# A change to a kernel

A Trainium2 kernel in raw Bass. Each change is traced through the code before it is run; then its result is given, and at the end why.

## The inputs

From the reference program:

~~~python
kernel_name = 'mk_gnn_resnorm_d1_gnn_r64_a9a081'
_drawn_inputs = setup_inputs
def setup_inputs(seed: int=0):
    np.random.seed(seed)
    _w = jnp.asarray
    def _rec_inputs():
        import jax
        import jax.numpy as jnp
        _gk = jax.random.key(seed)
        x = -0.000202 + 1 * jax.random.normal(jax.random.fold_in(_gk, 1), (100000, 64), jnp.float32)
        src = jax.random.randint(jax.random.fold_in(_gk, 2), (50000,), 0, 100000, jnp.int32)
        dst = jax.random.randint(jax.random.fold_in(_gk, 3), (50000,), 0, 100000, jnp.int32)
        _o = jnp.argsort(dst, stable=True)
        src = src[_o]
        dst = dst[_o]
        edge_attr_32 = -8.62073e-06 + 0.999901 * jax.random.normal(jax.random.fold_in(_gk, 12), (50000, 32), jnp.float32)
        return (x, src, dst, edge_attr_32)
    x, src, dst, edge_attr_32 = _rec_inputs()
    def _L0_gnn_setup():
        import jax, jax.numpy as jnp
        import numpy as np
        IN_DIM, E_DIM, OUT_DIM = (64, 32, 64)
        N_NODES, N_EDGES = (100000, 15625)
        NEG_SLOPE = 0.2
        key = jax.random.key(seed)
        ks = jax.random.split(key, 9)
        gain = float(np.sqrt(2.0))
        def xavier(k, shape):
            fan_out, fan_in = shape
            std = gain * np.sqrt(2.0 / (fan_in + fan_out))
            return jax.random.normal(k, shape, dtype=jnp.float32) * std
        nfeats = jax.random.normal(ks[0], (N_NODES, IN_DIM), dtype=jnp.float32)
        efeats = jax.random.normal(ks[1], (N_EDGES, E_DIM), dtype=jnp.float32)
        src = jax.random.randint(ks[2], (N_EDGES,), 0, N_NODES, dtype=jnp.int32)
        dst = jax.random.randint(ks[3], (N_EDGES,), 0, N_NODES, dtype=jnp.int32)
        proj_w = xavier(ks[4], (OUT_DIM, IN_DIM + E_DIM))
        attn_w = xavier(ks[5], (1, 2 * IN_DIM))
        attn_b = jnp.zeros((1,), dtype=jnp.float32)
        apply_w = xavier(ks[6], (OUT_DIM, IN_DIM + OUT_DIM))
        apply_b = jnp.zeros((OUT_DIM,), dtype=jnp.float32)
        return {'nfeats': nfeats, 'efeats': efeats, 'src': src, 'dst': dst, 'proj_w': proj_w, 'attn_w': attn_w, 'attn_b': attn_b, 'apply_w': apply_w, 'apply_b': apply_b}
    _L0_gnn_all = _L0_gnn_setup()
    _L0_gnn_in = {k: v for k, v in _L0_gnn_all.items() if k in ('proj_w', 'attn_w', 'attn_b', 'apply_w', 'apply_b')}
    del _L0_gnn_all
    return {'x': x, 'src': src, 'dst': dst, 'edge_attr_32': edge_attr_32, 'L0_gnn_proj_w': _L0_gnn_in['proj_w'], 'L0_gnn_attn_w': _L0_gnn_in['attn_w'], 'L0_gnn_attn_b': _L0_gnn_in['attn_b'], 'L0_gnn_apply_w': _L0_gnn_in['apply_w'], 'L0_gnn_apply_b': _L0_gnn_in['apply_b']}
def setup_inputs(seed=0):
    import zlib
    import numpy as np
    out = dict(_drawn_inputs(seed))
    spreads = {'L0_gnn_apply_b': (0.0, 0.1)}
    factors = {}
    for name, (base, spread) in spreads.items():
        noise = np.random.default_rng([zlib.crc32(name.encode()), seed]).standard_normal(out[name].shape)
        drawn = base * np.exp(spread * noise) if base else spread * noise
        out[name] = jnp.asarray(drawn.astype(out[name].dtype))
    for name, factor in factors.items():
        out[name] = (out[name] * factor).astype(out[name].dtype)
    return out
~~~

## The kernel

This version passes the check below. Parts that the changes do not touch are left out, as marked.

~~~python
import concourse.bass as bass
from concourse import mybir
from contextlib import ExitStack
FP32, BF16, I32 = mybir.dt.float32, mybir.dt.bfloat16, mybir.dt.int32
ALU, ACT, AX = mybir.AluOpType, mybir.ActivationFunctionType, mybir.AxisListType
P = 128
N_NODES, N_EDGES, F, FE = 100000, 50000, 64, 32
FV = F + FE
NPB = 224
PW = NPB // 2
NW = -(-N_NODES // NPB)
NQ = -(-NW // 4)
LAST_NODES = N_NODES - (NW - 1) * NPB
RING = 12
VRING = 6
NEAR = 6
NSB = -(-NQ // 4)
WC = -(-NSB * 16 // 80) * 16
NWP = 5 * WC
RE = 400
RQ = N_EDGES // RE
OT = 2
NO_NODE = 2 * N_NODES
BIG = 1.0e30
EPS = 1.0e-5
LEAK = 0.2
def gnn_kernel(nc, x, src, dst, ef, proj_w, attn_w, attn_b, apply_w, apply_b, out):
    pair_scratch = nc.dram_tensor("pair_scratch", (NWP, P), BF16, kind="Internal").ap()
    local_scratch = nc.dram_tensor("local_scratch", (NWP, P), BF16, kind="Internal").ap()
    ctx = ExitStack()
    with ctx:
        def sb(name, shape, dt=FP32):
            return ctx.enter_context(nc.sbuf_tensor(name, shape, dt))
        def sem(name):
            return ctx.enter_context(nc.semaphore(name))
        bank = [ctx.enter_context(nc.psum_tensor(f"bank{i}", [P, 512], FP32)) for i in range(8)]
# ... lines 37 to 45 left out
        part_i = sb("part_i", [P, 1], I32)
        part_f = sb("part_f", [P, 1])
        slot_i = sb("slot_i", [P, OT], I32)
        slot = sb("slot", [P, OT])
        pair_col_i = iota_i
        ones_col = sb("ones_col", [P, 1])
# ... lines 52 to 82 left out
        o_valid = sb("o_valid", [P, OT])
        start_row = sb("start_row", [1, NWP], I32)
        chunk_no = sb("chunk_no", [P, 1])
        block_no = sb("block_no", [P, 1])
        block_node = sb("block_node", [P, 1])
        last_node = sb("last_node", [P, 1])
        block_key = sb("block_key", [P, 1])
        chunk_begin = sb("chunk_begin", [P, 1])
        chunk_edge = sb("chunk_edge", [P, 1])
        chunk_node = sb("chunk_node", [P, 1])
        total_i = sb("total_i", [P, 1], I32)
        chunk_i = sb("chunk_i", [P, 2], I32)
        src_now = sb("src_now", [P, 2, 24], I32)
        v_sb = sb("v_sb", [P, VRING, 4, FV])
        x_sb = sb("x_sb", [PW, RING, 4, 2 * F])
        vt_sb = sb("vt_sb", [FV, 2, 4, P])
        xt_sb = sb("xt_sb", [P, RING, 4, PW])
        pair_b = sb("pair_b", [PW, 4, 4 * P], BF16)
        hot_t = sb("hot_t", [PW, 2, 4 * P], BF16)
        sd_rest = sb("sd_rest", [PW, 2, 8])
        sd_parts = sb("sd_parts", [PW, 2, 8, 3], BF16)
        ds_parts = sb("ds_parts", [P, 16, 6])
        dst_score = sb("dst_score", [P, 16])
        logit = sb("logit", [P, 16])
        logit_l = sb("logit_l", [P, 16])
        run_max = sb("run_max", [16, P])
        seg_max = sb("seg_max", [16, P])
        shifted = sb("shifted", [16, P])
        weight = sb("weight", [16, P])
        run_sum = sb("run_sum", [16, P])
        last_sum = sb("last_sum", [16, P])
        seg_sum = sb("seg_sum", [16, P])
        col_rcp = sb("col_rcp", [P, 16])
        alpha = sb("alpha", [P, 3, 16])
        hot = sb("hot", [P, 2, 4, PW])
        y2 = sb("y2", [P, RING, 4, 2, F + 1])
        r_sb = sb("r_sb", [PW, 4, 8, F])
        stats = sb("stats", [PW, 4, 8, 6])
        mean2 = sb("mean2", [PW, 4, 8])
# ... lines 122 to 130 left out
        def sb_early(name, shape, dt=FP32):
            return early.enter_context(nc.sbuf_tensor(name, shape, dt))
# ... lines 133 to 221 left out
        c_weight = sb("c_weight", [PW, 2, P])
        c_sum = sb("c_sum", [PW, 2])
        z_sum = sb("z_sum", [PW, 2])
        z_acc = sb("z_acc", [PW, 2, F])
        c_weight_t = sb("c_weight_t", [P, 2, PW])
        divisor = sb("divisor", [PW, 2])
        inverse = sb("inverse", [PW, 2])
        c_h = sb("c_h", [PW, 2, F])
        c_r = sb("c_r", [PW, 2, F])
        c_stats = sb("c_stats", [PW, 2, 6])
        c_moments = sb("c_moments", [PW, 2, 2])
        c_ln = sb("c_ln", [PW, 2])
        c_rstd = sb("c_rstd", [PW, 2])
        c_out = sb("c_out", [PW, 2, F])
        vt_ps = bank[0][0:FV, :].rearrange("p (w e) -> p w e", w=4)
        xt_ps = bank[1][:, 0:4 * PW].rearrange("p (w n) -> p w n", w=4)
        y_ps = bank[2][:, 0:4 * (F + 1)].rearrange("p (w f) -> p w f", w=4)
        h_ps = [bank[3], bank[4]]
        sd_ps = bank[5][0:PW, :].rearrange("p (r c) -> p r c", r=2)[:, :, 0:8]
        ds_ps = bank[6][:, 0:288].rearrange("p (r w c) -> p r w c", r=3, w=16)
        o_vt_ps = bank[0][0:FV, 0:OT * P]
        o_xt_ps = bank[0][0:F, OT * P:2 * OT * P]
        o_prod_ps = bank[1].rearrange("p (t c) -> p t c", t=OT)
        o_z_ps = bank[2][:, 0:OT * P].rearrange("p (t c) -> p t c", t=OT)
        o_key_ps = bank[5][:, 0:OT * P]
        o_logit_ps = bank[5][:, OT * P:2 * OT * P]
        across_ps = bank[7][:, 0:NWP]
        first_diag = y2[0:WC, RING - 1, :, :, :].rearrange("p w j f -> p (w j f)")[:, 0:NWP]
        across_ones = y2[0:WC, RING - 3, :, :, :].rearrange("p w j f -> p (w j f)")[:, 0:P]
        margin_diag = y2[0:WC, RING - 2, :, :, :].rearrange("p w j f -> p (w j f)")[:, 0:NWP]
        row_ps = bank[7][0:16, 0:P]
        weight_ps = bank[7][:, P:P + 16]
        sum_ps = bank[7][:, P + 16:P + 32]
        s_iota = sem("s_iota")
        s_weights = [sem(f"s_weights{i}") for i in range(11)]
        s_ds = sem("s_ds")
        s_pad = sem("s_pad")
# ... lines 259 to 288 left out
        s_hot_t = sem("s_hot_t")
        s_parts = sem("s_parts")
        s_score = sem("s_score")
        s_dst_part = sem("s_dst_part")
        s_logit = sem("s_logit")
        s_links = sem("s_links")
# ... lines 295 to 357 left out
        FIX_STEPS = 28
        def ge(eng, s, n):
            if not (isinstance(n, int) and n <= 0):
                eng.wait_ge(s, n)
        def part(eng):
            eng.sem_inc(s_parted, 1)
        def quads(eng, step, last_step):
            for q in range(last_step + 1):
                step(q, q % RING, q // RING)
        def all_stored(eng):
            for slot in range(3):
                n = len(range(slot, NQ, 3))
                extra = NW - 4 * (NQ - 1) - 1 if (NQ - 1) % 3 == slot else 0
                eng.wait_ge(s_store[slot], 16 * (n + extra + 1))
        def repair(eng, fix):
            eng.wait_ge(s_total, 1)
            total = eng.value_load(total_i[0:1, 0:1], min_val=0, max_val=2 * NW + N_EDGES // P)
            with eng.If(total > 0):
                with eng.Fori(0, total) as g:
                    fix(g)
        def is_quad(q):
            return not isinstance(q, int) or 0 <= q < NQ
        def is_pair_step(q, j):
            return j % 2 == 0 and is_quad(q - 12)
        def is_batch_step(q, j, lag):
            return (j - lag) % 4 == 3 and (not isinstance(q, int) or 3 <= q - lag < 4 * NSB)
        def slot_round(j, i, lag, ring):
            k = j - lag
            return k % ring, i * (RING // ring) + k // ring + 1
        block = ctx.enter_context(nc.Block())
        @block.sync
        def _(sp):
            def nodes(q, j):
                if isinstance(q, int) and q == NQ - 1:
                    for w in range(NW - 4 * (NQ - 1)):
                        g = 4 * q + w
                        n_here = min(NPB, N_NODES - g * NPB)
                        sp.dma_start(x_sb[0:n_here // 2, j, w, :],
                                     x[g * NPB:g * NPB + n_here, :].rearrange("(p j) f -> p (j f)", j=2)
                                     ).then_inc(s_x[j], 16)
                else:
                    sp.dma_start(x_sb[:, j, :, :],
                                 x[bass.ds(q * (4 * NPB), 4 * NPB), :].rearrange("(w p j) f -> p w (j f)", w=4, j=2)
                                 ).then_inc(s_x[j], 16)
# ... lines 402 to 406 left out
            sp.dma_start(prev_i[1:RQ, :], dst[0:(RQ - 1) * RE].rearrange("(q e) -> q e", e=RE)[:, RE - 1:RE],
                         allow_slow_non_contiguous=True).then_inc(s_weights[1], 16)
            sp.dma_start(proj_sb[:], proj_w).then_inc(s_weights[3], 16)
            sp.dma_start(a2_sb[:], apply_w[:, F:2 * F]).then_inc(s_weights[4], 16)
            sp.dma_start(a1_twice[:, 0:F], apply_w[:, 0:F]).then_inc(s_weights[5], 16)
            sp.dma_start(a1_twice[:, F:2 * F], apply_w[:, 0:F]).then_inc(s_weights[6], 16)
            sp.dma_start(edge_w[0:F, F:F + 1], attn_w[:, 0:F].rearrange("o f -> f o"),
                         allow_slow_non_contiguous=True).then_inc(s_weights[7], 16)
            sp.dma_start(attn_dst[0:F, 0:1], attn_w[:, F:2 * F].rearrange("o f -> f o"),
                         allow_slow_non_contiguous=True).then_inc(s_weights[8], 16)
            sp.dma_start(attn_dst[F:P, 1:2], attn_w[:, F:2 * F].rearrange("o f -> f o"),
                         allow_slow_non_contiguous=True).then_inc(s_weights[8], 16)
            sp.dma_start(attn_b_col[:], attn_b.unsqueeze(0).to_broadcast([P, 1])).then_inc(s_weights[9], 16)
            sp.dma_start(bias_f[:], apply_b.unsqueeze(0).to_broadcast([3, F])).then_inc(s_weights[10], 16)
            for q in range(NEAR):
                nodes(q, q)
            def features(q, j):
                if not is_quad(q):
                    return
                ge(sp, s_tr, q - VRING + 1)
                _, edges = nc.values_load_multi_w_load_instructions(
                    start_row[0:1, bass.ds(q * 4, 4)], engines=[mybir.EngineType.SP], min_val=0, max_val=N_EDGES - P,
                    skip_runtime_bounds_check_because="the row is clamped to N_EDGES - P where it is made")
                for w in range(4):
                    sp.dma_start(v_sb[:, j % VRING, w, F:FV], ef[bass.ds(edges[w], P), :]
                                 ).then_inc(s_ef[j % VRING], 16)
# ... lines 433 to 443 left out
            def load(q, j):
                if not is_quad(q):
                    return
                ge(sp, s_r, q - RING + 1)
                ge(sp, s_tr, q - RING + 1)
                if not isinstance(q, int) or q >= RING - 1:
                    nodes(q, j)
                ge(sp, s_hot_t, q - 3)
                sp.dma_start(pair_b[:, j % 4, :],
                             pair_scratch[bass.ds(q * 4, 4), :].rearrange("w e -> (w e)").unsqueeze(0)
                             .to_broadcast([PW, 4 * P])).then_inc(s_loc[j % 4], 16)
            def step(q, j, i):
# ... lines 456 to 458 left out
                if is_quad(m):
# ... lines 460 to 464 left out
                    if isinstance(m, int) and m == NQ - 1:
                        for w in range(NW - 4 * (NQ - 1)):
                            g = 4 * m + w
                            n_here = min(NPB, N_NODES - g * NPB)
                            sp.dma_start(out[g * NPB:g * NPB + n_here, :].rearrange("(p j) f -> p (j f)", j=2),
                                         out_sb[0:n_here // 2, slot, 2 * w:2 * w + 2, :]
                                         .rearrange("p c f -> p (c f)")).then_inc(s_store[slot], 16)
                    else:
                        sp.dma_start(out[bass.ds(m * (4 * NPB), 4 * NPB), :]
                                     .rearrange("(w p j) f -> p w (j f)", w=4, j=2),
                                     out_sb[:, slot, :, :].rearrange("p (w j) f -> p w (j f)", w=4)
                                     ).then_inc(s_store[slot], 16)
            load(0, 0)
            for q in range(NEAR, RING - 1):
# ... lines 479 to 482 left out
        def _(pool):
# ... lines 484 to 500 left out
            def step(q, j, i):
                if not is_quad(q):
                    return
                if j % 6 == 0:
                    pool.wait_ge(s_src, i * 2 + j // 6 + 1)
                ge(pool, s_tr, q - VRING + 1)
                part(pool)
                for w in range(4):
                    pool.indirect_dma_start(out=v_sb[:, j % VRING, w, 0:F], out_offset=None, in_=x,
                                            in_offset=bass.IndirectOffsetOnAxis(
                                                ap=src_now[:, j // 6, 4 * (j % 6) + w:4 * (j % 6) + w + 1], axis=0)
                                            ).then_inc(s_gath[j % VRING], 16)
# ... lines 513 to 542 left out
            def fix(g):
                pool.wait_ge(s_where, g + 1)
                part(pool)
                edge = pool.value_load(chunk_i[0:1, 0:1], min_val=0, max_val=N_EDGES - P)
                node = pool.value_load(chunk_i[0:1, 1:2], min_val=0, max_val=N_NODES - NPB)
                pool.dma_start(c_src[:], src[bass.ds(edge, P)].unsqueeze(1),
                               allow_slow_non_contiguous=True).then_inc(s_c_src, 16)
                pool.dma_start(c_x[:], x[bass.ds(node, NPB), :].rearrange("(p j) f -> p (j f)", j=2)
                               ).then_inc(s_c_x, 16)
                pool.dma_start(c_v[:, F:FV], ef[bass.ds(edge, P), :]).then_inc(s_c_ef, 16)
                pool.wait_ge(s_c_src, g * 16 + 16)
                part(pool)
                pool.indirect_dma_start(out=c_v[:, 0:F], out_offset=None, in_=x,
                                        in_offset=bass.IndirectOffsetOnAxis(ap=c_src[:, 0:1], axis=0)
                                        ).then_inc(s_c_gath, 16)
                pool.dma_start(c_dst_i[:], dst[bass.ds(edge, P)].unsqueeze(0).to_broadcast([PW, P])
                               ).then_inc(s_c_dst, 16)
                pool.wait_ge(s_c_out, g + 1)
                part(pool)
                all_stored(pool)
                pool.dma_start(out[bass.ds(node, NPB), :].rearrange("(p j) f -> p (j f)", j=2),
                               c_out[:].rearrange("p j f -> p (j f)")).then_inc(s_c_store, 16)
                pool.wait_ge(s_c_store, g * 16 + 16)
                part(pool)
            repair(pool, fix)
        @block.scalar
        def _(act):
            nc.scalar.preload_act_table_set("natural_log_exp_and_others")
            def step(q, j, i):
                m = q - 13
                if is_quad(q):
                    act.wait_ge(s_tr, q + 1)
                    ge(act, s_ys, q - 1)
                    nc.scalar.copy(vt_sb[:, j % 2, :, :], vt_ps)
                    ge(act, s_h, q - RING + 1)
                    nc.scalar.copy(xt_sb[:, j, :, :], xt_ps).then_inc(s_cp, 1)
                    if j % 6 == 5 and not (isinstance(q, int) and q + 7 >= NQ):
                        act.wait_ge(s_setup, 1)
                        nc.scalar.copy(src_now[:, j // 6, :], src_col[:, bass.ds((q + 7) * 4, 24)]).then_inc(s_src, 1)
                def scales():
                    t, at = i * 6 + (j - 12) // 2, (j - 12) % 4
                    act.wait_ge(s_var, t * 3 + 3)
                    nc.scalar.activation(ln_var[:, at:at + 2, :], var64[:, at:at + 2, :], ACT.Ln,
                                         bias=eps_col[0:PW, :], scale=1.0 / F).then_inc(s_ln, 1)
                    act.wait_ge(s_ln, t * 2 + 1)
                    nc.scalar.activation(rstd[:, at:at + 2, :], ln_var[:, at:at + 2, :], ACT.Exp,
                                         scale=-0.5).then_inc(s_ln, 1)
                def normalise():
                    act.wait_ge(s_shift, i * 6 + (j - 13) // 2 + 1)
                    slot, n = slot_round(j, i, 13, 3)
                    act.wait_ge(s_store[slot], 16 * n)
                    for b in range(8):
                        last = nc.scalar.activation(out_sb[:, slot, b, :], r_sb[:, (j - 13) % 4, b, :], ACT.Identity,
                                                    bias=shift[:, (j - 13) % 4, b:b + 1],
                                                    scale=rstd[:, (j - 13) % 4, b:b + 1])
                    last.then_inc(s_norm, 1)
                if isinstance(q, int) and q == NQ + 10:
                    normalise()
                    scales()
                else:
                    if is_pair_step(q, j):
                        scales()
                    if is_quad(m) and not (isinstance(q, int) and m == NQ - 1):
                        normalise()
                if is_batch_step(q, j, 3):
                    k = i * 3 + (j - 6) // 4
                    act.wait_ge(s_soft, k * 6 + 3)
                    ge(act, s_col, k)
                    nc.scalar.activation(weight[:], shifted[:], ACT.Exp).then_inc(s_exp, 1)
                if isinstance(q, int) and q == NQ + 1:
                    act.wait_ge(s_o_tr, 1)
                    nc.scalar.copy(o_vt[:].rearrange("p t e -> p (t e)"), o_vt_ps)
                    nc.scalar.copy(o_xt[:].rearrange("p t e -> p (t e)"), o_xt_ps).then_inc(s_o_cp, 1)
                if isinstance(q, int) and q == NQ + 5:
                    act.wait_ge(s_o_max, 1)
                    nc.scalar.activation(o_weight[:], o_drop[:], ACT.Exp).then_inc(s_o_exp, 1)
                if isinstance(q, int) and q == NQ + 9:
                    act.wait_ge(s_o_var, 1)
                    nc.scalar.activation(o_ln[:], o_moments[:, :, 1], ACT.Ln, bias=eps_col[:]).then_inc(s_o_ln, 1)
# ... lines 622 to 624 left out
            def fix(g):
                act.wait_ge(s_c_max, g + 1)
                nc.scalar.activation(scale[:], drop[:], ACT.Exp)
                for half in range(2):
                    last = nc.scalar.activation(c_exp[:, half, :], c_logit[:, half, :], ACT.Exp,
                                                bias=minus_max[:, half:half + 1])
                last.then_inc(s_c_exp, 1)
                act.wait_ge(s_c_var, g + 1)
                nc.scalar.activation(c_ln[:], c_moments[:, :, 1], ACT.Ln, bias=eps_col[0:PW, :]
                                     ).then_inc(s_c_ln, 1)
                act.wait_ge(s_c_ln, g + 1)
                nc.scalar.activation(c_rstd[:], c_ln[:], ACT.Exp, scale=-0.5).then_inc(s_c_rstd, 1)
            repair(act, fix)
        @block.tensor
        def _(pe):
# ... lines 640 to 646 left out
            pe.wait_ge(s_weights[3], 16)
            nc.tensor.matmul(bank[1][0:FV, 0:F], proj_sb[:], a2_t[:], start=True, stop=True).then_inc(s_ew, 1)
            pe.wait_ge(s_holds, 1)
            for c in range(5):
                nc.tensor.matmul(bank[2][0:WC, c:c + 1], above_last[:, c * WC:(c + 1) * WC], ones_col[0:RQ, :],
                                 start=True, stop=True)
            for c in range(5):
                nc.tensor.matmul(bank[3 + c][0:WC, 0:RE], holds[:, c * WC:(c + 1) * WC], dst_rows[:],
                                 start=True, stop=True).then_inc(s_rows, 1)
            pe.wait_ge(s_first_diag, 1)
            nc.tensor.matmul(across_ps, across_ones, first_diag, start=True, stop=True).then_inc(s_first_row, 1)
            pe.wait_ge(s_srcf, 1)
            for c in range(4):
                nc.tensor.transpose(bank[1][:, c * WC:(c + 1) * WC], win_src[:, c, :], ident[0:WC, 0:WC])
            nc.tensor.transpose(bank[3][:, 0:WC], win_src[:, 4, :], ident[0:WC, 0:WC]).then_inc(s_src_t, 1)
            pe.wait_ge(s_local, 1)
            for c in range(4):
                nc.tensor.transpose(bank[0][:, c * WC:(c + 1) * WC], local[:, c, :], ident[0:WC, 0:WC])
            nc.tensor.transpose(bank[2][:, 0:WC], local[:, 4, :], ident[0:WC, 0:WC]).then_inc(s_loc_t, 1)
            pe.wait_ge(s_setup, 1)
            def step(q, j, i):
                a, b, c = q - 1, q - 2, q - 9
                if q == 3:
                    pe.wait_ge(s_margin, 1)
                    nc.tensor.matmul(across_ps, across_ones, margin_diag, start=True, stop=True
                                     ).then_inc(s_margin_row, 1)
                if is_quad(a):
                    pe.wait_ge(s_cp, a + 1)
                    ge(pe, s_ycp, a)
                    for w in range(4):
                        at = w * (F + 1)
                        nc.tensor.matmul(bank[2][:, at:at + P], vt_sb[:, (j - 1) % 2, w, :], edge_w[:],
                                         start=True, stop=True)
                    ge(pe, s_parts, a * 4 - 2)
                    for w in range(4):
                        at = 256 * ((j - 1) % 2) + 2 * w
                        last = nc.tensor.matmul(bank[5][0:PW, at:at + PW],
                                                xt_sb[:, (j - 1) % RING, w, :], attn_dst[:], start=True, stop=True)
                    last.then_inc(s_ys, 1)
                if is_quad(b):
                    pe.wait_ge(s_parts, b * 4 + 4)
                    pe.wait_ge(s_hot_t, b + 1)
                    kd = (j - 2) // 4 % 3
                    if (j - 2) % 4 == 0:
                        ge(pe, s_dst_part, i * 3 + (j - 2) // 4)
                    for w in range(4):
                        last = nc.tensor.matmul(ds_ps[:, kd, 4 * ((j - 2) % 4) + w, :],
                                                hot_t[:, (j - 2) % 2, w * P:(w + 1) * P],
                                                sd_parts[:, (j - 2) % 2, 2 * w:2 * w + 2, :]
                                                .rearrange("p j t -> p (j t)"), start=True, stop=True)
                    last.then_inc(s_score, 1)
                if is_batch_step(q, j, 3):
                    k = i * 3 + (j - 6) // 4
                    pe.wait_ge(s_logit, k * 4 + 4)
                    ge(pe, s_alpha, k)
                    nc.tensor.transpose(row_ps, logit_l[:], ident[:]).then_inc(s_row, 1)
                if is_batch_step(q, j, 5):
                    k = i * 3 + (j - 8) // 4
                    pe.wait_ge(s_soft, k * 6 + 6)
                    part(pe)
                    nc.tensor.transpose(weight_ps, weight[:], ident[0:16, 0:16])
                    nc.tensor.transpose(sum_ps, seg_sum[:], ident[0:16, 0:16]).then_inc(s_col, 1)
                if is_quad(q):
                    slot, n = slot_round(j, i, 0, VRING)
                    pe.wait_ge(s_gath[slot], n * 64)
                    pe.wait_ge(s_ef[slot], n * 64)
                    ge(pe, s_cp, q)
                    for w in range(4):
                        nc.tensor.transpose(vt_ps[:, w, :], v_sb[:, slot, w, :], ident[:])
                    rows = NW - 4 * (NQ - 1) if isinstance(q, int) and q == NQ - 1 else 1
                    pe.wait_ge(s_x[j], i * 16 + 16 * rows)
                    for w in range(4):
                        last = nc.tensor.transpose(xt_ps[:, w, :], x_sb[:, j, w, :], ident[0:PW, 0:PW])
                    last.then_inc(s_tr, 1)
                if is_quad(c):
                    h = h_ps[(j - 9) % 2]
                    ge(pe, s_r, c - 1)
                    if isinstance(q, int) and c == NQ - 1:
                        pe.wait_ge(s_ycp, NQ)
                    nc.tensor.matmul(h[0:PW, :], ones3[:, 0:PW], bias3[:], start=True, stop=False)
                    for w in range(4):
                        at = w * 2 * F
                        nc.tensor.matmul(h[0:PW, at:at + 2 * F], xt_sb[:, (j - 9) % RING, w, :], node_w[:],
                                         start=False, stop=False)
                        if w == 0:
                            pe.wait_ge(s_hot, c + 1)
                        last = nc.tensor.matmul(h[0:PW, at:at + 2 * F], hot[:, (j - 9) % 2, w, :],
                                                y2[:, (j - 9) % RING, w, :, 0:F],
                                                start=False, stop=(w == 3))
                    last.then_inc(s_h, 1)
                if isinstance(q, int) and q == NQ + 1:
                    pe.wait_ge(s_parts, 4 * NQ)
                    pe.wait_ge(s_o_key, 1)
                    for t in range(OT):
                        last = nc.tensor.transpose(o_key_ps[:, t * P:(t + 1) * P], o_wide[:, t, :], ident[:])
                    last.then_inc(s_o_key_row, 1)
                if isinstance(q, int) and q == NQ:
                    pe.wait_ge(s_cp, NQ)
                    pe.wait_ge(s_o_ef, 16 * OT)
                    pe.wait_ge(s_o_vx, 16 * OT)
                    pe.wait_ge(s_o_x, 16 * OT)
                    for t in range(OT):
                        nc.tensor.transpose(o_vt_ps[:, t * P:(t + 1) * P], o_v[:, t, :], ident[:])
                    for t in range(OT):
                        last = nc.tensor.transpose(o_xt_ps[:, t * P:(t + 1) * P], o_x[:, t, :], ident[:])
                    last.then_inc(s_o_tr, 1)
                if isinstance(q, int) and q == NQ + 2:
                    pe.wait_ge(s_o_cp, 1)
                    for t in range(OT):
                        nc.tensor.matmul(o_prod_ps[:, t, 0:F], o_vt[:, t, :], edge_w[:, 0:F], start=True, stop=True)
                        nc.tensor.matmul(o_prod_ps[:, t, F:F + 1], o_vt[:, t, :], edge_w[:, F:F + 1],
                                         start=True, stop=False)
                        nc.tensor.matmul(o_prod_ps[:, t, F:F + 1], o_xt[:, t, :], attn_dst[0:F, 0:1],
                                         start=False, stop=True)
                        nc.tensor.matmul(o_prod_ps[:, t, F + 1:2 * F + 1], o_xt[:, t, :], node_w[0:F, 0:F],
                                         start=True, stop=False)
                        last = nc.tensor.matmul(o_prod_ps[:, t, F + 1:2 * F + 1], ones3[:, 0:P], bias3[:, 0:F],
                                                start=False, stop=True)
                    last.then_inc(s_o_prod, 1)
                if isinstance(q, int) and q == NQ + 4:
                    pe.wait_ge(s_o_logit, 1)
                    for t in range(OT):
                        last = nc.tensor.transpose(o_logit_ps[:, t * P:(t + 1) * P], o_wide[:, t, :], ident[:])
                    last.then_inc(s_o_logit_row, 1)
                if isinstance(q, int) and q == NQ + 7:
                    pe.wait_ge(s_ycp, NQ)
                    pe.wait_ge(s_o_yw, 1)
                    for t in range(OT):
                        for u in range(OT):
                            last = nc.tensor.matmul(o_z_ps[:, t, 0:F + 1], o_mask[:, u, t * P:(t + 1) * P],
                                                    o_yw[:, u, :], start=(u == 0), stop=(u == OT - 1))
                    last.then_inc(s_o_z, 1)
            quads(pe, step, NQ - 1 + 9)
            pe.wait_ge(s_o_out, 1)
            pe.wait_ge(s_cp, NQ)
            pe.wait_ge(s_parts, 4 * NQ)
            pe.wait_ge(s_r, NQ)
            def fix(g):
                pe.wait_ge(s_c_x, g * 16 + 16)
                nc.tensor.transpose(bank[1][:, 0:PW], c_x[:], ident[0:PW, 0:PW])
                pe.wait_ge(s_c_gath, g * 16 + 16)
                pe.wait_ge(s_c_ef, g * 16 + 16)
                nc.tensor.transpose(bank[1][0:FV, P:2 * P], c_v[:], ident[:]).then_inc(s_c_tr, 1)
                pe.wait_ge(s_c_cp, g + 1)
                nc.tensor.matmul(bank[5][0:PW, 0:P], attn_src_wide[:], c_vt[:], start=True, stop=True)
                nc.tensor.matmul(bank[5][0:PW, P:P + 2], c_xt[:], attn_dst[:, 0:2], start=True, stop=True)
                nc.tensor.matmul(bank[5][:, 256:256 + F], c_vt[:], edge_w[:, 0:F], start=True, stop=True
                                 ).then_inc(s_c_prod, 1)
                nc.tensor.matmul(bank[3][0:PW, 0:2 * F], c_xt[:], node_w[:], start=True, stop=False)
                nc.tensor.matmul(bank[3][0:PW, 0:2 * F], ones3[:, 0:PW], bias3[:, 0:2 * F], start=False, stop=True)
                pe.wait_ge(s_c_weight, g + 1)
                for half in range(2):
                    last = nc.tensor.transpose(bank[1][:, half * PW:(half + 1) * PW], c_weight[:, half, :],
                                               ident[0:PW, 0:PW])
                last.then_inc(s_c_wt, 1)
                pe.wait_ge(s_c_wcp, g + 1)
                for half in range(2):
                    last = nc.tensor.matmul(bank[4][0:PW, half * F:(half + 1) * F], c_weight_t[:, half, :], c_y[:],
                                            start=True, stop=True)
                last.then_inc(s_c_z, 1)
            repair(pe, fix)
        @block.vector
        def _(dve):
            steps = [0]
            def done(ins):
                steps[0] += 1
                ins.then_inc(s_ds, 1)
                dve.wait_ge(s_ds, steps[0])
# ... lines 815 to 822 left out
            dve.wait_ge(s_iota, 7)
            nc.vector.tensor_copy(slot[:], slot_i[:])
            nc.vector.tensor_copy(order[:], order_i[:])
            nc.vector.tensor_copy(node_id[:], node_i[:])
            nc.vector.tensor_copy(base[:], base_i[:])
            nc.vector.tensor_copy(part_f[:], part_i[:])
            nc.vector.tensor_copy(starts[:], iota_i[:])
            for s in range(2):
# ... lines 831 to 871 left out
            for k in range(3):
                last = nc.vector.tensor_scalar(pick[:, k:k + 1], part_f[0:3, :], float(k), None, ALU.is_equal)
            done(last)
            done(nc.vector.tensor_scalar(bias_sum[:], bias_hi[:], pick[:, 0:1], None, ALU.mult))
# ... lines 876 to 989 left out
            def crowded_edges(n):
# ... lines 991 to 998 left out
                elif n == 2:
# ... lines 1000 to 1008 left out
                    done(nc.vector.tensor_scalar(o_wall[:], o_mask[:], -1.0, BIG, ALU.add, ALU.mult))
                    done(nc.vector.scalar_tensor_tensor(o_last[:], slot[:], float(NPB), o_last[:],
                                                        ALU.mult, ALU.is_equal))
                    done(nc.vector.scalar_tensor_tensor(o_last[:], o_dst[:], float(-NO_NODE), o_last[:],
# ... lines 1013 to 1054 left out
            def link():
                dve.wait_ge(s_batch_local, 16)
                done(nc.vector.tensor_tensor(same[:, :, 1:P], batch_local[:, :, 1:P], batch_local[:, :, 0:P - 1],
                                             ALU.is_equal))
                nc.vector.tensor_scalar(apart, same, -1.0, 1.0, ALU.mult, ALU.add)
                done(nc.vector.tensor_scalar(wall, same, -1.0, BIG, ALU.add, ALU.mult))
            def step(q, j, i):
                a, c, e = q - 1, q - 9, q - 10
                if isinstance(q, int) and q == 3:
                    link()
                if q == 4:
                    dve.wait_ge(s_margin_row, 1)
                    nc.vector.tensor_copy(margin_row[:], across_ps)
                if 12 <= q < 92 and q % 5 == 2:
                    chunk_table((q - 7) // 5)
                if 92 <= q < 97:
                    where(done, q - 91)
                def variance(n):
                    if not is_pair_step(q, j):
                        return
                    k, at = i * 6 + (j - 12) // 2, (j - 12) % 4
                    mine = [v[:, at:at + 2, :] for v in (halves, mean2, moment, spread, var64)]
                    if n == 1:
                        st = stats[:, at:at + 2, :, :]
                        upto = min(q - 10, NQ) if isinstance(q, int) else q - 10
                        dve.wait_ge(s_stat, upto)
                        nc.vector.tensor_tensor(mine[0], st[:, :, :, 1], st[:, :, :, 4], ALU.subtract)
                        nc.vector.tensor_tensor(mine[1], st[:, :, :, 1], st[:, :, :, 4], ALU.add)
                        nc.vector.tensor_tensor(mine[2], st[:, :, :, 2], st[:, :, :, 5], ALU.add
                                                ).then_inc(s_var, 1)
                    elif n == 2:
                        dve.wait_ge(s_var, k * 3 + 1)
                        nc.vector.scalar_tensor_tensor(mine[3], mine[0], F / 4.0, mine[0], ALU.mult, ALU.mult
                                                       ).then_inc(s_var, 1)
                    else:
                        dve.wait_ge(s_var, k * 3 + 2)
                        nc.vector.tensor_tensor(mine[4], mine[3], mine[2], ALU.add).then_inc(s_var, 1)
                if j % 2 == 1 and is_quad(q - 13):
                    k, at = i * 6 + (j - 13) // 2, (j - 13) % 4
                    dve.wait_ge(s_ln, k * 2 + 2)
                    nc.vector.scalar_tensor_tensor(shift[:, at:at + 2, :], mean2[:, at:at + 2, :], -0.5,
                                                   rstd[:, at:at + 2, :], ALU.mult, ALU.mult).then_inc(s_shift, 1)
                if is_quad(c):
                    kc, at = (j - 9) // 4, 4 * ((j - 9) % 4)
                    ge(dve, s_h, c - 1)
                    dve.wait_ge(s_alpha, i * 3 + kc + 1)
                    for w in range(4):
                        last = nc.vector.tensor_scalar(hot[:, (j - 9) % 2, w, :], order[:],
                                                       pair_col[:, bass.ds(c * 4 + w, 1)],
                                                       alpha[:, kc % 3, at + w:at + w + 1], ALU.is_equal, ALU.mult)
                    last.then_inc(s_hot, 1)
                variance(1)
                if is_quad(a):
                    slot, n = slot_round(j, i, 1, 4)
                    dve.wait_ge(s_loc[slot], n * 16)
                    ge(dve, s_score, a - 1)
                    nc.vector.tensor_scalar(hot_t[:, (j - 1) % 2, :], pair_b[:, slot, :], part_f[0:PW, :], None,
                                            ALU.is_equal).then_inc(s_hot_t, 1)
                variance(2)
                if is_quad(e):
                    dve.wait_ge(s_h, e + 1)
                    dve.wait_ge(s_norm, e + 1)
                    nc.vector.scalar_tensor_tensor(r_sb[:, (j - 10) % 4, :, :].rearrange("p c f -> p (c f)"),
                                                   h_ps[(j - 10) % 2][0:PW, :], 0.0,
                                                   x_sb[:, (j - 10) % RING, :, :].rearrange("p w f -> p (w f)"),
                                                   ALU.max, ALU.add).then_inc(s_r, 1)
                variance(3)
                part16 = [sd_parts[:, (j - 1) % 2, :, t] for t in range(3)]
                scores = sd_ps[:, (j - 1) % 2, :]
                same_now, apart_now, wall_now = [links_now[:, t, :] for t in range(3)]
                def moments(first, end):
                    if not is_quad(e):
                        return
                    if first == 0:
                        dve.wait_ge(s_r, e + 1)
                    for b in range(first, end):
                        last = nc.vector.bn_stats(stats[:, (j - 10) % 4, b, :], r_sb[:, (j - 10) % 4, b, :])
                    if end == 8:
                        last.then_inc(s_stat, 1)
                def split(n):
                    if not is_quad(a):
                        return
                    if n == 0:
                        dve.wait_ge(s_ys, a + 1)
                        nc.vector.tensor_tensor(y2[:, (j - 1) % RING, :, :, :],
                                                y_ps.unsqueeze(2).to_broadcast([P, 4, 2, F + 1]),
                                                parity[:, bass.ds(a * 4, 4), :].unsqueeze(3)
                                                .to_broadcast([P, 4, 2, F + 1]), ALU.mult).then_inc(s_ycp, 1)
                        nc.vector.tensor_copy(part16[0], scores).then_inc(s_parts, 1)
                        return
                    dve.wait_ge(s_parts, a * 4 + n)
                    if n == 1:
                        nc.vector.tensor_tensor(sd_rest[:, (j - 1) % 2, :], scores, part16[0],
                                                ALU.subtract).then_inc(s_parts, 1)
                    elif n == 2:
                        nc.vector.tensor_copy(part16[1], sd_rest[:, (j - 1) % 2, :]).then_inc(s_parts, 1)
                    else:
                        nc.vector.tensor_tensor(part16[2], sd_rest[:, (j - 1) % 2, :], part16[1],
                                                ALU.subtract).then_inc(s_parts, 1)
                def batch(n):
                    if is_batch_step(q, j, 2):
                        logits(n, i * 3 + (j - 5) // 4)
                    elif is_batch_step(q, j, 3):
                        maxima(n, i * 3 + (j - 6) // 4)
                    elif is_batch_step(q, j, 4):
                        sums(n, i * 3 + (j - 7) // 4)
                    elif is_batch_step(q, j, 5):
                        alphas(n, i * 3 + (j - 8) // 4)
                def logits(n, k):
                    if n == 1:
                        upto = min(q - 1, NQ) if isinstance(q, int) else q - 1
                        dve.wait_ge(s_score, upto)
                        nc.vector.tensor_tensor(ds_parts[:].rearrange("p w (j t) -> p w j t", j=2),
                                                ds_ps[:, (j - 5) // 4 % 3, :, :]
                                                .rearrange("p w (j t) -> p w j t", j=2),
                                                parity[:, bass.ds(k * 16, 16), :].unsqueeze(3)
                                                .to_broadcast([P, 16, 2, 3]), ALU.mult).then_inc(s_dst_part, 1)
                    elif n == 2:
                        dve.wait_ge(s_dst_part, k + 1)
                        nc.vector.tensor_reduce(dst_score[:], ds_parts[:], AX.X, ALU.add).then_inc(s_logit, 1)
                    elif n == 3:
# ... lines 1176 to 1192 left out
                    elif n == 5:
                        dve.wait_ge(s_logit, k * 4 + 3)
                        ge(dve, s_row, k)
                        nc.vector.scalar_tensor_tensor(logit_l[:], logit[:], LEAK, logit[:], ALU.mult, ALU.max
                                                       ).then_inc(s_logit, 1)
# ... lines 1198 to 1210 left out
                def sums(n, k):
# ... lines 1212 to 1219 left out
                    elif n == 3:
                        dve.wait_ge(s_soft, k * 6 + 5)
                        ge(dve, s_col, k)
                        nc.vector.tensor_tensor_scan(seg_sum[:, ::-1], same_now[:, P:0:-1], last_sum[:, ::-1], 0.0,
                                                     ALU.mult, ALU.add).then_inc(s_soft, 1)
                def alphas(n, k):
                    if n == 1:
                        dve.wait_ge(s_col, k + 1)
                        nc.vector.reciprocal(col_rcp[:], sum_ps).then_inc(s_alpha_step, 1)
                    elif n == 2:
                        dve.wait_ge(s_alpha_step, k + 1)
                        nc.vector.tensor_tensor(alpha[:, (j - 8) // 4 % 3, :], weight_ps, col_rcp[:], ALU.mult
                                                ).then_inc(s_alpha, 1)
# ... lines 1233 to 1248 left out
                batch(5)
                if isinstance(q, int) and q == NQ + 11:
                    slot, n = slot_round(j + 1, i, 13, 3)
                    dve.wait_ge(s_shift, NQ // 2)
                    dve.wait_ge(s_store[slot], 16 * n)
                    for b in range(8):
                        last = nc.vector.tensor_scalar(out_sb[:, slot, b, :], r_sb[:, (NQ - 1) % 4, b, :],
                                                       rstd[:, (NQ - 1) % 4, b:b + 1],
                                                       shift[:, (NQ - 1) % 4, b:b + 1], ALU.mult, ALU.add)
# ... lines 1258 to 1268 left out
                def then(ins):
                    fixed[0] += 1
                    ins.then_inc(s_fix, 1)
                    dve.wait_ge(s_fix, g * FIX_STEPS + fixed[0])
# ... lines 1273 to 1353 left out
_INS = ["x", "src", "dst", "edge_attr_32", "L0_gnn_proj_w", "L0_gnn_attn_w", "L0_gnn_attn_b", "L0_gnn_apply_w",
        "L0_gnn_apply_b"]
def kernel(**inputs):
# ... lines 1357 to 1362 left out
    for name in _INS:
        a = _np.ascontiguousarray(inputs[name])
        arrays[f"in_{name}"] = a
        args.append(nc.dram_tensor(f"in_{name}", a.shape, _mybir.dt.from_np(a.dtype), kind="ExternalInput").ap())
    args.append(nc.dram_tensor("out_0", (N_NODES, F), _mybir.dt.float32, kind="ExternalOutput").ap())
# ... lines 1368 to 1371 left out
~~~

## The check

Each version is built for the chip and then run in the instruction-level simulator with its race detector on. The run must end, and the outputs must be finite and agree with the reference within bounds. A version can fail by a data race, a semaphore race, a deadlock, NaN or inf, wrong values, a read of memory that it has not written, or a refusal by the build. The simulator fills memory that was never written with NaN and refuses most reads of bytes that still belong to an earlier tile.

## Change 1, to the kernel above

~~~diff
--- before.py
+++ after.py
@@ -98,9 +98,9 @@
         vt_sb = sb("vt_sb", [FV, 2, 4, P])
         xt_sb = sb("xt_sb", [P, RING, 4, PW])
         pair_b = sb("pair_b", [PW, 4, 4 * P], BF16)
-        hot_t = sb("hot_t", [PW, 2, 4 * P], BF16)
-        sd_rest = sb("sd_rest", [PW, 2, 8])
-        sd_parts = sb("sd_parts", [PW, 2, 8, 3], BF16)
+        hot_t = sb("hot_t", [PW, 4, 4 * P], BF16)
+        sd_rest = sb("sd_rest", [PW, 2, 2, 8])
+        sd_parts = sb("sd_parts", [PW, 4, 8, 3], BF16)
         ds_parts = sb("ds_parts", [P, 16, 6])
         dst_score = sb("dst_score", [P, 16])
         logit = sb("logit", [P, 16])
@@ -237,7 +237,7 @@
         xt_ps = bank[1][:, 0:4 * PW].rearrange("p (w n) -> p w n", w=4)
         y_ps = bank[2][:, 0:4 * (F + 1)].rearrange("p (w f) -> p w f", w=4)
         h_ps = [bank[3], bank[4]]
-        sd_ps = bank[5][0:PW, :].rearrange("p (r c) -> p r c", r=2)[:, :, 0:8]
+        sd_ps = bank[5][0:PW, :].rearrange("p (r c) -> p r c", r=4)[:, :, 0:8]
         ds_ps = bank[6][:, 0:288].rearrange("p (r w c) -> p r w c", r=3, w=16)
         o_vt_ps = bank[0][0:FV, 0:OT * P]
         o_xt_ps = bank[0][0:F, OT * P:2 * OT * P]
@@ -677,24 +677,25 @@
                         at = w * (F + 1)
                         nc.tensor.matmul(bank[2][:, at:at + P], vt_sb[:, (j - 1) % 2, w, :], edge_w[:],
                                          start=True, stop=True)
-                    ge(pe, s_parts, a * 4 - 2)
+                    ge(pe, s_parts, (a // 2 - 1) * 4 + 2)
                     for w in range(4):
-                        at = 256 * ((j - 1) % 2) + 2 * w
+                        at = P * ((j - 1) % 4) + 2 * w
                         last = nc.tensor.matmul(bank[5][0:PW, at:at + PW],
                                                 xt_sb[:, (j - 1) % RING, w, :], attn_dst[:], start=True, stop=True)
                     last.then_inc(s_ys, 1)
-                if is_quad(b):
-                    pe.wait_ge(s_parts, b * 4 + 4)
+                if is_quad(b) and b % 2 == 1:
+                    pe.wait_ge(s_parts, b // 2 * 4 + 4)
                     pe.wait_ge(s_hot_t, b + 1)
-                    kd = (j - 2) // 4 % 3
-                    if (j - 2) % 4 == 0:
-                        ge(pe, s_dst_part, i * 3 + (j - 2) // 4)
-                    for w in range(4):
-                        last = nc.tensor.matmul(ds_ps[:, kd, 4 * ((j - 2) % 4) + w, :],
-                                                hot_t[:, (j - 2) % 2, w * P:(w + 1) * P],
-                                                sd_parts[:, (j - 2) % 2, 2 * w:2 * w + 2, :]
-                                                .rearrange("p j t -> p (j t)"), start=True, stop=True)
-                    last.then_inc(s_score, 1)
+                    kd = b // 4 % 3
+                    if b % 4 == 1:
+                        ge(pe, s_dst_part, b // 4)
+                    for u in (b - 1, b):
+                        for w in range(4):
+                            last = nc.tensor.matmul(ds_ps[:, kd, 4 * (u % 4) + w, :],
+                                                    hot_t[:, u % 4, w * P:(w + 1) * P],
+                                                    sd_parts[:, u % 4, 2 * w:2 * w + 2, :]
+                                                    .rearrange("p j t -> p (j t)"), start=True, stop=True)
+                        last.then_inc(s_score, 1)
                 if is_batch_step(q, j, 3):
                     k = i * 3 + (j - 6) // 4
                     pe.wait_ge(s_logit, k * 4 + 4)
@@ -735,7 +736,7 @@
                                                 start=False, stop=(w == 3))
                     last.then_inc(s_h, 1)
                 if isinstance(q, int) and q == NQ + 1:
-                    pe.wait_ge(s_parts, 4 * NQ)
+                    pe.wait_ge(s_parts, 2 * NQ)
                     pe.wait_ge(s_o_key, 1)
                     for t in range(OT):
                         last = nc.tensor.transpose(o_key_ps[:, t * P:(t + 1) * P], o_wide[:, t, :], ident[:])
@@ -779,7 +780,7 @@
             quads(pe, step, NQ - 1 + 9)
             pe.wait_ge(s_o_out, 1)
             pe.wait_ge(s_cp, NQ)
-            pe.wait_ge(s_parts, 4 * NQ)
+            pe.wait_ge(s_parts, 2 * NQ)
             pe.wait_ge(s_r, NQ)
             def fix(g):
                 pe.wait_ge(s_c_x, g * 16 + 16)
@@ -1107,8 +1108,8 @@
                 if is_quad(a):
                     slot, n = slot_round(j, i, 1, 4)
                     dve.wait_ge(s_loc[slot], n * 16)
-                    ge(dve, s_score, a - 1)
-                    nc.vector.tensor_scalar(hot_t[:, (j - 1) % 2, :], pair_b[:, slot, :], part_f[0:PW, :], None,
+                    ge(dve, s_score, a - 3)
+                    nc.vector.tensor_scalar(hot_t[:, (j - 1) % 4, :], pair_b[:, slot, :], part_f[0:PW, :], None,
                                             ALU.is_equal).then_inc(s_hot_t, 1)
                 variance(2)
                 if is_quad(e):
@@ -1119,8 +1120,9 @@
                                                    x_sb[:, (j - 10) % RING, :, :].rearrange("p w f -> p (w f)"),
                                                    ALU.max, ALU.add).then_inc(s_r, 1)
                 variance(3)
-                part16 = [sd_parts[:, (j - 1) % 2, :, t] for t in range(3)]
-                scores = sd_ps[:, (j - 1) % 2, :]
+                two = (a - 1) // 2 * 2 % 4
+                part16 = [sd_parts[:, two:two + 2, :, t] for t in range(3)]
+                scores = sd_ps[:, two:two + 2, :]
                 same_now, apart_now, wall_now = [links_now[:, t, :] for t in range(3)]
                 def moments(first, end):
                     if not is_quad(e):
@@ -1140,16 +1142,19 @@
                                                 y_ps.unsqueeze(2).to_broadcast([P, 4, 2, F + 1]),
                                                 parity[:, bass.ds(a * 4, 4), :].unsqueeze(3)
                                                 .to_broadcast([P, 4, 2, F + 1]), ALU.mult).then_inc(s_ycp, 1)
+                    if a % 2 == 0:
+                        return
+                    if n == 0:
                         nc.vector.tensor_copy(part16[0], scores).then_inc(s_parts, 1)
                         return
-                    dve.wait_ge(s_parts, a * 4 + n)
+                    dve.wait_ge(s_parts, a // 2 * 4 + n)
                     if n == 1:
-                        nc.vector.tensor_tensor(sd_rest[:, (j - 1) % 2, :], scores, part16[0],
+                        nc.vector.tensor_tensor(sd_rest[:, a // 2 % 2, :, :], scores, part16[0],
                                                 ALU.subtract).then_inc(s_parts, 1)
                     elif n == 2:
-                        nc.vector.tensor_copy(part16[1], sd_rest[:, (j - 1) % 2, :]).then_inc(s_parts, 1)
+                        nc.vector.tensor_copy(part16[1], sd_rest[:, a // 2 % 2, :, :]).then_inc(s_parts, 1)
                     else:
-                        nc.vector.tensor_tensor(part16[2], sd_rest[:, (j - 1) % 2, :], part16[1],
+                        nc.vector.tensor_tensor(part16[2], sd_rest[:, a // 2 % 2, :, :], part16[1],
                                                 ALU.subtract).then_inc(s_parts, 1)
                 def batch(n):
                     if is_batch_step(q, j, 2):
~~~

### Trace

**1. Hunks in diff order.**
- Buffers: `hot_t` goes from 2 to 4 slots, `sd_rest` becomes `[PW, 2, 2, 8]`, and `sd_parts` goes from 2 to 4 slots.
- `sd_ps`: bank 5 is viewed as four 128-column slots instead of two of 256.
- PE score projection: the `s_parts` wait becomes `(a // 2 - 1) * 4 + 2`, and the write offset becomes `P * ((j - 1) % 4) + 2 * w`.
- PE destination scores: they run only for odd `b`, covering `b - 1` and `b`. The `s_parts`, `s_dst_part` and `kd` formulas change. `s_score` still rises once per quad.
- PE tail: two waits go from `4 * NQ` to `2 * NQ`.
- DVE `hot_t`: slot `(j - 1) % 4`, wait `s_score >= a - 3`.
- DVE `split`: the three-part split runs on odd `a` only, over slots `two:two + 2`. `y2` still runs for every `a`.

**2. Constants.** NW = ceil(100000/224) = 447, NQ = 112, NSB = 28. The printed `quads` passes Python integers. RING = 12 is a multiple of 4, so `(j - 1) % 4` equals `a % 4`. NQ is even, so the pairs are (0,1) to (110,111) and none is left half done.

**3. Do the bank 5 writes stay in their slots?** Each matmul writes `at:at + PW`, 112 columns. Slot 0 takes 0..111, 2..113, 4..115 and 6..117. Slot 3 with w = 3 has at = 390 and ends at 502, below 512. No write reaches the next slot, which starts 128 further on. Columns 2w and 2w+1 keep w's product, because w+1 starts at 2w+2. Every matmul has start and stop set, so clearing written-bits over the bank harms no open group. The view `r=4` has c = 128, matching the offsets.

**4. Can PE write bank 5 while DVE reads it?** DVE reads `scores` only at n = 0 and n = 1 for odd a, after `dve.wait_ge(s_ys, a + 1)`. Pair m (a = 2m+1) reads after s_ys reaches 2m+2, so both PE writes of the pair are complete. The next PE write is a = 2m+2, which waits for s_parts >= 4m+2; that is the n = 1 subtraction, the last PSUM read.
- First trips: a = 0 and a = 1 give -2 and skip, and no split has read the bank yet.
- a = 2 and a = 3 wait for 2.
- Middle: a = 50 and a = 51 wait for 24*4+2 = 98, pair 24's subtraction.
- Last: a = 110 and a = 111 wait for 54*4+2 = 218.

The Trainium skill's PSUM page makes a same-bank meeting of two engines an error even at different columns, so the four slots alone would not help. These waits keep the engines apart in time.

**5. Is the split right inside DVE?** a = 1 gives two = 0; a = 3 gives 2; a = 5 gives 0; a = 111 gives 110 % 4 = 2. Source and destinations are all `[PW, 2, 8]`. Pair m starts at count 4m, and n = 1, 2, 3 wait for 4m+1, 4m+2, 4m+3, so each read of `part16[0]`, `sd_rest` and `part16[1]` has a semaphore behind its writer. That matters, since the skill's VectorE page says the DRAIN alone does not protect such a read. `sd_rest[:, a // 2 % 2]` was last used by pair m-2; pair m-1's n = 3 wait of 4(m-1)+3 already covers that use. Only `scores` comes from PSUM in these instructions, and all start at partition 0.

**6. Can DVE overwrite `sd_parts` before PE has read it?** Pair m's slots last held pair m-2, quads 2m-4 and 2m-3. PE must have reached s_score 2m-2. In the same DVE step, a = 2m+1, the earlier line `ge(dve, s_score, a - 3)` waits for exactly 2m-2, ahead of `split(0)`: `hot_t` is made before `split` is even defined. For a = 5 the wait is 2, covering quads 0 and 1. The margin is zero, but the count is right.

**7. Is `hot_t` protected?** Quad a replaces quad a-4, whose score makes s_score a-3. That is the wait. For a = 4 it needs 1, and PE's first pair (b = 1) gives 1 and then 2. PE reads `hot_t[:, u % 4]` for u = b-1 and b after s_hot_t >= b+1, so both are written. `pair_b` reuse still waits for s_hot_t >= q-3, and s_hot_t still rises once per quad.

**8. Does PE read complete parts and use the right bank 6 region?** For b = 1 it waits for s_parts 4; for b = 51 it waits for 25*4+4 = 104; for b = 111 it waits for 224. Each is the end of that pair's split. kd = b // 4 % 3: b = 1 and 3 give 0, 5 and 7 give 1, 9 and 11 give 2, 13 gives 0. The reader uses `(j - 5) // 4 % 3`: at q = 5 it is 0, at q = 9 it is 1, at q = 13 (j = 1) it is -1 % 3 = 2. Matches. Columns 4*(u % 4)+w fill all 16 windows.

**9. Bank 6 conflict?** The first write of batch k is now at b = 4k+1, with `ge(pe, s_dst_part, b // 4)` waiting for k, so DVE's read of batch k-1 has ended. DVE reads batch k at q = 4k+5, waiting for s_score q-1 = 4k+4, which b = 4k+3 completes. The last is q = 113 and count 112, with NQ = 112. Nothing else in that batch writes during the read.

**10. Deadlock?** PE step q needs splits ending by DVE step q-1 for odd b = q-2. Its bank 5 wait needs pair a//2-1: for a = 2m that pair ends in DVE step 2m, while PE is in step 2m+1. DVE step 2m needs s_ys 2m from PE step 2m. DVE's `hot_t` for a = 2m+1, step 2m+2, needs the score from PE step 2m-1. PE's s_dst_part k at step 4k+3 needs the read at DVE step 4k+1. The logits read at step 4k+5 needs PE's same step, whose scoring depends on DVE step 4k+4. No cycle appears among the printed waits.

**11. Did an unchanged transfer lose a wait?** Bank 2 reuse still has `ge(pe, s_ycp, a)`, and the `y2` line runs for even a too, because its return comes afterwards. `vt_sb` still relies on s_ys, incremented per quad. `y2` ring reuse is covered by `dve.wait_ge(s_h, e + 1)`. The margin row in bank 7 is followed by the unchanged s_logit wait on PE, from a later DVE instruction.

**12. Tail.** s_parts ends at 56*4 = 224 = 2*NQ. Both tail waits ask for 224, reached in DVE step 112, before the key transposes of q = 113 overwrite bank 5. The old value 448 would have hung; both printed places are updated.

**13. Space and left-out lines.** Growth is 2048 + 64 + 96 = 2208 bytes per partition; the total cannot be formed from the printed allocations. Lines 1233 to 1248, with the calls of `split`, and parts of `crowded_edges`, `maxima`, `sums`, `logits` and `fix` are left out and decide nothing here.

**14. Weighing.** No fault stands. The riskiest new access is the split's write of `sd_parts[:, two:two + 2]` against PE's reads of pair m-2. It is closed by `ge(dve, s_score, a - 3)` in the same step. Bank 5 is closed by `(a // 2 - 1) * 4 + 2`. The arithmetic on each value is unchanged, so the forecast is a pass, with the remaining doubt in the unseen allocations and call order.

Verdict before the run: it passes the check (chance of passing: 90 in 100).

### Result

The version passed the check. It also gave the right result on a Trainium2 chip.

## Why change 1 passed

A near version failed with a data race:

~~~text
PsumBankConflict: PSUM bank conflict (core 0): PE WRITE(bank5) and the earlier DVE READ(bank5) both use PSUM bank 5, partitions 0-31, and nothing orders them: the earlier instruction is DVE instruction #90 and engine PE is only synchronized with DVE instructions through #88.
Prior Instruction I-12821 : DVE TensorTensor wait:S[s_parts]>=1 out=[dt.float32@sd_rest_set:[[32, 112], [1, 16]]] in=[dt.float32@bank5_set:[[512, 112], [128, 2], [1, 8]], dt.bfloat16@sd_parts_set:[[96, 112], [3, 16]]] op=AluOpType.subtract  update:S[s_parts]++1
[cut]
~~~

From that version to this one:

~~~diff
--- before.py
+++ after.py
@@ -678,5 +678,5 @@
                         nc.tensor.matmul(bank[2][:, at:at + P], vt_sb[:, (j - 1) % 2, w, :], edge_w[:],
                                          start=True, stop=True)
-                    ge(pe, s_parts, (a // 2 - 2) * 4 + 2)
+                    ge(pe, s_parts, (a // 2 - 1) * 4 + 2)
                     for w in range(4):
                         at = P * ((j - 1) % 4) + 2 * w
~~~

The place most easily broken is PSUM bank 5. PE writes scores there per quad, but DVE now reads two quads at once, on odd `a` only: in the `tensor_copy` to `part16[0]` and in the subtraction into `sd_rest`, the pair's second `s_parts` increment. Pair m's subtraction brings the count to 4m+2. PE's next write, a = 2m+2, waits for `(a // 2 - 1) * 4 + 2`, which is 4m+2, so the last read is over. For a = 2 that is 2.

The near version has `(a // 2 - 2) * 4 + 2`. It gives -2 for a = 2, and `ge` skips the wait. Its message names a DVE TensorTensor subtract with `wait:S[s_parts]>=1` reading bank 5, which is pair 0's subtraction. PE was ordered only through DVE #88, the read being #90. The PE write is likely that of a = 2, and #88 likely the `y2` product that `ge(pe, s_ycp, a)` waits for.

The four 128-column slots do not help. The message counts the bank and partitions, and the Trainium skill's PSUM page likewise makes two engines collide on one bank and 32-partition quadrant even at disjoint columns. Reuse of `sd_parts` and `hot_t` is held by `ge(dve, s_score, a - 3)`. The near version on a chip: not run.

The trace in hindsight. Step 4 decided it: it took pair m's second `s_parts` increment as the last bank 5 read and matched it to PE's wait, 4m+2 at a = 2m+2 (2, 98 and 218 recount correctly), and said that the four slots alone would not order the engines. The near version's message confirms this. Recounted, steps 6 to 10 also hold: 2m-2 for `sd_parts`, a-3 for `hot_t`, 104 and 224 for the parts, 4k+4 for the batch read. Step 13's growth of 2208 bytes is right. Step 13 rested on left-out allocations and on the unseen calls of `split`; the pass settles the space and the call order. Step 14 ranks `sd_parts` as riskiest, while the near failure was in bank 5, which it also named with its closing line.

To carry over. When a consumer on another engine starts handling PSUM results in pairs, recompute the producer's wait so that its first write after a pair waits for that pair's last read of the bank; separate columns in the same bank and quadrant do not replace that wait.
